# A change to a kernel

A Trainium2 kernel in raw Bass. Each change is traced through the code before it is run; then its result is given, and at the end why.

## The inputs

From the reference program:

~~~python
kernel_name = 'mk_hybrid_d1_jaxref_r8_64bb93'
~~~

The reference program's inputs, by name, type and shape:

~~~text
L0_attn_a_x: float32 [8, 512, 128]
L0_attn_a_Wq: float32 [128, 128]
L0_attn_a_Wk: float32 [128, 128]
L0_attn_a_Wv: float32 [128, 128]
L0_attn_a_Wb: float32 [16, 128]
L0_attn_a_Wo: float32 [128, 128]
L0_attn_a_conv_q: float32 [128, 4]
L0_attn_a_conv_k: float32 [128, 4]
L0_attn_a_conv_v: float32 [128, 4]
L0_attn_a_o_norm_w: float32 [8]
L0_attn_b_Wq: float32 [128, 128]
L0_attn_b_Wk: float32 [128, 128]
L0_attn_b_Wv: float32 [128, 128]
L0_attn_b_Wo: float32 [128, 128]
L0_attn_b_bo: float32 [128]
L0_ffn_Wg: float32 [128, 8]
L0_ffn_W1: float32 [8, 128, 256]
L0_ffn_W2: float32 [8, 256, 128]
~~~

## The kernel

This version passes the check below. Parts that the changes do not touch are left out, as marked.

~~~python
from contextlib import ExitStack
import concourse.bass as bass
from concourse import mybir
F32 = mybir.dt.float32
F32R = mybir.dt.float32r
ALU = mybir.AluOpType
ACT = mybir.ActivationFunctionType
AX_X = mybir.AxisListType.X
B, L, D = 8, 512, 128
H, HD = 16, 8
KC = 4
E, FF = 8, 256
EV = E // 2
CH = 64
NCH = L // CH
NT = B * CH
J = NT // 128
BS = 4
NB = CH // BS
O_GROUPS = ((0, 6), (6, 12), (12, NB))
PAIRS = BS * (BS - 1) // 2
FC = FF // 128
HV = HD + 1
# ... lines 24 to 26 left out
def due(count):
    return not isinstance(count, int) or count > 0
def held(eng, count):
    return count if isinstance(count, int) else eng.snap(eng.to_reg(count))
def bc(ap, axis, n):
    ap = ap.unsqueeze(axis)
    shape = list(ap.shape)
    shape[axis] = n
    return ap.to_broadcast(shape)
def build(nc, d, out):
    with ExitStack() as ctx:
        def sb(name, shape, dtype=F32):
            return ctx.enter_context(nc.sbuf_tensor(name, shape, dtype))
        def sem(name):
            return ctx.enter_context(nc.semaphore(name))
# ... lines 42 to 48 stand in the diff
        wtap_h = sb("wtap_h", [128, 3 * KC + 1, D], F32R)
        wtap_l = sb("wtap_l", [128, 3 * KC + 1, D], F32R)
# ... lines 51 to 60 left out
        w2 = sb("w2", [128, E, FC, D])
# ... lines 62 to 83 left out
        pin = sb("pin", [128, 2, HD, CH])
# ... lines 85 to 87 left out
        wv = sb("wv", [128, 2 * HD, CH])
# ... lines 89 to 92 left out
        prod = prod_mem[:].rearrange("p (n m e j) -> p n m e j", n=NB, m=HD, e=HV)
# ... lines 94 to 96 left out
        hist = hist_mem[:].rearrange("p (n m d s) -> p n m d s", n=NB + 1, m=HD, d=HD)
# ... lines 98 to 113 left out
        xf = sb("xf", [128, J, D])
        xfT = sb("xfT", [128, NT])
# ... lines 116 to 123 stand in the diff
        pick = sb("pick", [128, J, E])
        psum = sb("psum", [128, J])
        rsum = sb("rsum", [128, J])
        gate = sb("gate", [128, J, E])
        gate_now = sb("gate_now", [128, J, E])
# ... lines 129 to 150 left out
        lin_at = [slice(oq_size + NT * k, oq_size + NT * (k + 1)) for k in range(3)]
        lin = oq_mem[:, lin_at[0]].rearrange("p (j d) -> p j d", j=J)
        linT = oq_mem[:, lin_at[1]]
        x3 = oq_mem[:, lin_at[2]].rearrange("p (j d) -> p j d", j=J)
        bank = ctx.enter_context(nc.psum_tensor("bank", [128, 8, 512], F32))
        TB, QB, KB, MB, XB, ZB, YB = 0, 1, 2, 3, 4, 5, 7
        k_now = bank[:, TB, :].rearrange("p (d t) -> p d t", d=HD)
        nw = bank[:, YB, :].rearrange("p (d t) -> p d t", d=HD)
        def y_bank(e, wide):
            return YB if wide and e % 2 else XB
        s_qkv = nc.dram_tensor("s_qkv", [NCH, 3, B, D, CH], F32, kind="Internal").ap()
        s_beta = nc.dram_tensor("s_beta", [NCH, B, H, CH], F32, kind="Internal").ap()
        s_o = nc.dram_tensor("s_o", [B, H, HD, CH], F32, kind="Internal").ap()
# ... lines 164 to 175 left out
        beta_ready, silu_ready = sem("beta_ready"), sem("silu_ready")
        squared, norms, norm_max = sem("squared"), sem("norms"), sem("norm_max")
# ... lines 178 to 184 stand in the diff
        o_squared, o_norms, o_log = sem("o_squared"), sem("o_norms"), sem("o_log")
        o_rnorm, on_ready, o_projected = sem("o_rnorm"), sem("on_ready"), sem("o_projected")
# ... lines 187 to 190 left out
        routed, route, lsub_ready = sem("routed"), sem("route"), sem("lsub_ready")
        pexp_ready, gate_ready, gate_taken = sem("pexp_ready"), sem("gate_ready"), sem("gate_taken")
        z_ready, hid_ready, y_part = sem("z_ready"), sem("hid_ready"), sem("y_part")
        even_scaled, odd_scaled = sem("even_scaled"), sem("odd_scaled")
        added, odd_added = sem("added"), sem("odd_added")
# ... lines 196 to 204 left out
        x3_ready = sem("x3_ready")
        psum_inv = sem("psum_inv")
# ... lines 207 to 223 stand in the diff
        @block.sync
        def _(sp):
            def load_x(c):
                taken = held(sp, J * c)
                sp.wait_ge(go, 1)
                if due(taken):
                    sp.wait_ge(xn_ready, taken)
                sp.dma_start(x_in[:].rearrange("p j d -> p (j d)"), d["x"][c]).then_inc(x_loaded, 16)
            def pairs_out(c):
# ... lines 233 to 238 left out
                    sp.dma_start(s_qkv[c, z].rearrange("b p t -> p b t"),
                                 qkv[:, z, :].rearrange("p (b t) -> p b t", b=B)).then_inc(qkv_stored, 16)
# ... lines 241 to 251 stand in the diff
                                 s_qkv[c, z + 1].rearrange("b (h d) t -> (b h) (d t)", h=H)).then_inc(kv_loaded, 16)
                sp.dma_start(beta_p[:], s_beta[c].rearrange("b h t -> (b h) t")).then_inc(kv_loaded, 16)
            def q_in(c):
                last, matched, stored = held(sp, c), held(sp, 3 * c), held(sp, 16 * 4 * (c + 1))
                sp.wait_ge(go, 1)
                sp.wait_ge(qkv_stored, stored)
                if due(last):
                    sp.wait_ge(q_turned, last)
                    sp.wait_ge(qk_products, matched)
                sp.dma_start(q_p[:].rearrange("p d t -> p (d t)"),
                             s_qkv[c, 0].rearrange("b (h d) t -> (b h) (d t)", h=H)).then_inc(q_loaded, 16)
            def heads_out(c):
                last, this, stored = held(sp, c), held(sp, NG * (c + 1)), held(sp, 16 * (c + 1))
# ... lines 265 to 270 left out
                sp.wait_ge(o_stored, stored)
# ... lines 272 to 284 left out
            def load_mid(c):
                last, stored = held(sp, c), held(sp, 16 * (c + 1))
# ... lines 287 to 349 left out
        def _(pool):
# ... lines 351 to 362 left out
            tt = nc.gpsimd.tensor_tensor
            keys, values = wv[:, 0:HD], wv[:, HD:2 * HD]
            by_step = wv[:].rearrange("p f (n j) -> p f j n", j=BS)
            k_step = pin[:, 0].rearrange("p d (n j) -> p d j n", j=BS)
            q_step = q_p[:].rearrange("p d (n j) -> p d j n", j=BS)
            turned = q_t[:].rearrange("p (n j) d -> p n j d", j=BS)
            def delta_keys(c):
# ... lines 370 to 376 stand in the diff
                    last = tt(kk[:, :, FIRST[i]:FIRST[i + 1]], by_step[:, 0:HD, i + 1:], bc(k_step[:, :, i], 2, BS - 1 - i),
                              ALU.mult)
                    last.then_inc(pre, 1)
                tt(values, pin[:, 1], bc(beta_p[:], 1, HD), ALU.mult).then_inc(pre, 1)
            def delta_solve(c):
                base = PRE_OPS * c + 2 + BS - 1
                pool.wait_ge(kdot_ready, c + 1)
                for i in range(BS - 1):
                    part = wv_part[:, :, 0:BS - 1 - i]
                    pool.wait_ge(pre, base + 2 * i)
                    tt(part, bc(by_step[:, :, i], 2, BS - 1 - i), bc(kdot[:, FIRST[i]:FIRST[i + 1]], 1, 2 * HD), ALU.mult
                       ).then_inc(pre, 1)
                    pool.wait_ge(pre, base + 2 * i + 1)
                    tt(by_step[:, :, i + 1:], by_step[:, :, i + 1:], part, ALU.subtract).then_inc(pre, 1)
            def delta_queries(c):
# ... lines 392 to 395 left out
                tt(qk[:, :, 0], q_step[:, :, 0], k_step[:, :, 0], ALU.mult).then_inc(qk_products, 1)
                tt(qk[:, :, 1:3], bc(q_step[:, :, 1], 2, 2), k_step[:, :, 2:4], ALU.mult).then_inc(qk_products, 1)
                tt(qk[:, :, 3], q_step[:, :, 2], k_step[:, :, 3], ALU.mult).then_inc(qk_products, 1)
            def delta_outputs(c, g):
                first, end = O_GROUPS[g]
                n, at = slice(first, end), GROUP_OPS * (NG * c + g)
# ... lines 402 to 432 left out
            def step1(i, ahead=True, moe=True):
                if ahead:
                    delta_keys(i + 1)
                if not moe:
                    delta_outputs(i, 0)
                if ahead:
                    delta_solve(i + 1)
                if moe:
                    delta_outputs(i, 0)
                    moe_add(i - 2, 3)
                if ahead:
                    delta_queries(i + 1)
                delta_outputs(i, 1)
                if moe:
                    moe_add(i - 2, 5)
                    moe_finish(i - 2)
                delta_outputs(i, 2)
# ... lines 450 to 466 left out
        def _(act):
            def norm_rows(src, dst, neg_mean, square_sum, rstd, c, mean_ready, centred, squared, log, ready, done):
# ... lines 469 to 479 left out
                nc.scalar.activation(rstd[:], square_sum[:], ACT.Ln, bias=eps_ln[:], scale=1.0 / D).then_inc(log, 1)
                act.wait_ge(log, c + 1)
                nc.scalar.activation(rstd[:], rstd[:], ACT.Exp, scale=-0.5).then_inc(ready, 1)
                act.wait_ge(ready, c + 1)
                for j in range(J):
                    nc.scalar.activation(dst[:, j], dst[:, j], ACT.Copy, scale=rstd[:, j:j + 1]).then_inc(done, 1)
# ... lines 486 to 493 left out
            def lin_rstd(c):
# ... lines 495 to 497 left out
                nc.scalar.activation(rstd[:], rstd[:], ACT.Exp, scale=-0.5).then_inc(rstd_ready, 1)
            def delta_turn(c):
                act.wait_ge(q_loaded, 16 * (c + 1))
# ... lines 501 to 506 stand in the diff
                    act.wait_ge(projected, 4 * c)
                if not first:
                    for x in (xnT_h, xnT_l):
                        nc.scalar.copy(x[:, :, 0:KC - 1], x[:, :, CH:CH + KC - 1]).then_inc(halo_kept, 1)
                    act.wait_ge(halo_kept, 2 * c)
                nc.scalar.copy(xnT_h[:, :, KC - 1:], bank[:, tb, :].rearrange("p (b t) -> p b t", b=B)
                               ).then_inc(xnT_ready, 1)
            def prep_sigmoid(c, z):
                src = bank[:, (QB, KB, QB)[z], :]
                act.wait_ge(projected, 4 * c + z + 1)
                nc.scalar.activation(sig[:, z], src, ACT.Exp, scale=-1.0).then_inc(sig_exp, 1)
                act.wait_ge(sig_exp, 3 * c + z + 1)
                nc.scalar.activation(sig[:, z], sig[:, z], ACT.Ln, bias=one_col[:]).then_inc(sig_log, 1)
                act.wait_ge(sig_log, 3 * c + z + 1)
                nc.scalar.activation(sig[:, z], sig[:, z], ACT.Exp, scale=-1.0).then_inc(sig_ready, 1)
            def prep_beta(c):
# ... lines 523 to 525 left out
                nc.scalar.activation(beta_T[:], bank[0:H, KB, :], ACT.Exp, scale=-1.0).then_inc(beta_exp, 1)
# ... lines 527 to 529 left out
                nc.scalar.activation(beta_T[:], beta_T[:], ACT.Exp, scale=-1.0).then_inc(beta_ready, 1)
# ... lines 531 to 558 left out
            def moe_exp(n):
                act.wait_ge(lsub_ready, n + 1)
                nc.scalar.activation(pexp[:].rearrange("p j e -> p (j e)"), lsub[:].rearrange("p j e -> p (j e)"),
                                     ACT.Exp).then_inc(pexp_ready, 1)
            def moe_split(n):
                act.wait_ge(xfT_ready, n + 1)
                if due(FC * E * n):
                    act.wait_ge(z_ready, FC * E * n)
                nc.scalar.copy(xT_h[:], xfT[:]).then_inc(xT_ready, 1)
            def moe_expert(n, e):
                if due(E * n + e - 1):
                    act.wait_ge(y_part, E * n + e - 1)
                for f in range(FC):
                    act.wait_ge(z_ready, FC * (E * n + e) + f + 1)
                    nc.scalar.activation(hid[:, e % 2, f], bank[:, ZB + f, :], ACT.Relu).then_inc(hid_ready, 1)
# ... lines 574 to 579 left out
            def moe_scale(n, e, wide=True):
                act.wait_ge(y_part, E * n + e + 1)
                if e < 2:
                    act.wait_ge(gate_taken, n + 1)
                if e % 2 == 0:
                    if due(EV * n + e // 2):
                        act.wait_ge(added, EV * n + e // 2)
# ... lines 587 to 589 left out
                elif e > 3:
                    act.wait_ge(odd_added, EV * n + e // 2 - 1)
                for j in range(J):
                    last = nc.scalar.activation((x_odd if e == 1 else y_odd if e % 2 else y_even)[:, j],
# ... lines 594 to 615 stand in the diff
                if moe:
                    moe_expert(n, 3)
# ... lines 618 to 644 stand in the diff
                    prep_norm(c)
            def lin_xT(c):
# ... lines 647 to 649 left out
                nc.scalar.copy(linT, bank[:, TB, :]).then_inc(xnT_ready, 1)
# ... lines 651 to 669 left out
            def lin_outT(c):
                act.wait_ge(lin_transposed, c + 1)
                nc.scalar.copy(linT, bank[:, MB, :]).then_inc(linT_ready, 1)
# ... lines 673 to 677 left out
            nc.scalar.copy(wtap_h[:], wtap).then_inc(taps_split, 1)
# ... lines 679 to 685 left out
            prep_xnT(1, tb=TB)
            prep_norm(0)
            for z in range(3):
                prep_sigmoid(1, z)
            prep_beta(1)
            prep_square(1)
# ... lines 692 to 704 stand in the diff
                moe_scale(n - 1, 7)
                if lin:
                    lin_v(i)
                moe_expert(n, 1)
# ... lines 709 to 734 left out
                if pre:
                    lin_exp(i + 1)
                if lin:
                    moe_exp(n + 1)
                else:
                    moe_scale(n, 7)
# ... lines 741 to 747 stand in the diff
            moe_scale(n, 0)
            moe_scale(n, 1)
            moe_expert(n, 3)
            lin_xT(0)
            moe_scale(n, 2)
            moe_expert(n, 4)
# ... lines 754 to 773 left out
        def _(pe):
# ... lines 775 to 789 left out
            def prep_project(c, z):
                if z == 0:
                    pe.wait_ge(xnT_ready, c + 1)
                    pe.wait_ge(xnT_rest, c + 1)
                if z < 2:
                    if due(c):
                        pe.wait_ge(qk_ready, 2 * c)
                else:
                    pe.wait_ge(silu_ready, 3 * c + 1)
                split_matmul(bank[:, (QB, KB, QB)[z], :],
                             [(KC * z + k, slice(k, k + CH)) for k in range(KC)]).then_inc(projected, 1)
            def prep_beta(c):
                pe.wait_ge(silu_ready, 3 * c + 2)
                split_matmul(bank[:, KB, :], [(3 * KC, slice(KC - 1, KC - 1 + CH))]).then_inc(projected, 1)
# ... lines 804 to 810 left out
            def out_norms(c):
                pe.wait_ge(o_squared, c + 1)
                if due(c):
                    pe.wait_ge(routed, c)
                if due(c):
                    pe.wait_ge(lsub_ready, c)
                nc.tensor.matmul(bank[:, MB, :], ones_block[:], osq[:], start=True, stop=True).then_inc(o_norms, 1)
            def out_project(c):
                pe.wait_ge(on_ready, c + 1)
                for j in range(J):
                    last = nc.tensor.matmul(bank[:, MB, 128 * j:128 * j + 128], on[:, 128 * j:128 * j + 128], wo_n[:],
# ... lines 822 to 834 left out
            def moe_up(n, e):
                if e == 0:
                    pe.wait_ge(xT_ready, n + 1)
                    pe.wait_ge(xT_rest, n + 1)
                for f in range(FC):
                    if due(FC * (E * n + e - 1) + f + 1):
                        pe.wait_ge(hid_ready, FC * (E * n + e - 1) + f + 1)
                    part = slice(128 * f, 128 * f + 128)
                    nc.tensor.matmul(bank[:, ZB + f, :], w1_h[:, e, part], xT_h[:], start=True, stop=False)
                    nc.tensor.matmul(bank[:, ZB + f, :], w1_h[:, e, part], xT_l[:], start=False, stop=False)
                    nc.tensor.matmul(bank[:, ZB + f, :], w1_l[:, e, part], xT_h[:], start=False, stop=True
                                     ).then_inc(z_ready, 1)
            def moe_down(n, e, wide=True, first=False):
                pe.wait_ge(hid_ready, FC * (E * n + e + 1))
                if e % 2 == 0 and wide and not first:
                    pe.wait_ge(even_scaled, scaled_even(n) + e // 2)
                elif e % 2 == 0:
                    if due(EV * n + e // 2):
                        pe.wait_ge(odd_scaled, EV * n + e // 2)
                elif not wide:
                    pe.wait_ge(added, EV * n + e // 2 + 1)
                elif first:
                    pe.wait_ge(step, 4 * NB * NCH)
                elif due(EV * n + e // 2):
                    pe.wait_ge(odd_scaled, EV * n + e // 2)
                for j in range(J):
                    tokens = slice(128 * j, 128 * j + 128)
                    for f in range(FC):
                        last = nc.tensor.matmul(bank[:, y_bank(e, wide), tokens], hid[:, e % 2, f, tokens], w2[:, e, f],
                                                start=(f == 0), stop=(f == FC - 1))
                last.then_inc(y_part, 1)
            def moe_expert(n, e, wide=True, first=False):
                moe_up(n, e)
                if e >= 1:
# ... lines 869 to 896 stand in the diff
                if moe:
# ... lines 898 to 907 stand in the diff
                    moe_down(n, E - 1, wide=False)
# ... lines 909 to 911 left out
            prep_transpose(0, tb=TB)
# ... lines 913 to 931 left out
            def lin_project(c):
# ... lines 933 to 938 left out
                for b in range(B):
                    for par in range(2):
                        last = nc.tensor.matmul(bank[64 * par:64 * par + 64, TB, 64 * b:64 * b + 64],
                                                linT[:, CH * b:CH * b + CH], wv_b[:, par], start=True, stop=True)
                last.then_inc(v_projected, 1)
            def lin_ktok(c):
                pe.wait_ge(phi_ready, 3 * c + 2)
                pe.wait_ge(lsub_ready, NCH + c)
                for half in range(2):
                    if half == 1:
                        pe.wait_ge(v_ready, 2 * (c + 1))
                    for q in range(4):
                        b = 4 * half + q
                        last = nc.tensor.transpose(bank[:, (MB, TB)[half], 128 * q:128 * q + 128],
                                                   phi_k[:, b].rearrange("p r t -> p (r t)"), ident[:])
                    last.then_inc(k_transposed, 1)
            def lin_scores(c, j):
                if j == 0:
                    taken = held(pe, c + 1)
                    pe.wait_ge(go, 1)
                    pe.wait_ge(qbd_ready, taken)
# ... lines 960 to 1079 left out
        def _(dve):
            tt, ts, stt, red = (nc.vector.tensor_tensor, nc.vector.tensor_scalar, nc.vector.scalar_tensor_tensor,
# ... lines 1082 to 1090 left out
            def normed(dst, src, mvt, r, j, done):
                ts(dst[:, j], src[:, j], mvt[:, j, 0:1], r[:, j:j + 1], ALU.subtract, ALU.mult).then_inc(done, 1)
# ... lines 1093 to 1096 left out
            def prep_silu(c, z):
                dve.wait_ge(sig_ready, 3 * c + z + 1)
                if z == 0:
                    if due(16 * 4 * c):
                        dve.wait_ge(qkv_stored, 16 * 4 * c)
                tt(qkv[:, z], bank[:, (QB, KB, QB)[z], :], sig[:, z], ALU.mult).then_inc(silu_ready, 1)
            def prep_qk(c):
                dve.wait_ge(norm_ready, c + 1)
# ... lines 1105 to 1123 stand in the diff
                    if g and n == begin - 1 and not first:
# ... lines 1125 to 1137 stand in the diff
                red(hist[:, n + 1, :, :, BS], hist[:, n], AX_X, ALU.add).then_inc(step, 1)
            def delta_kdot(c):
                dve.wait_ge(pre, PRE_OPS * c + BS)
                red(kdot[:], kk[:].rearrange("p d k n -> p k n d"), AX_X, ALU.add).then_inc(kdot_ready, 1)
            def delta_qdot(c):
                dve.wait_ge(qk_products, 3 * (c + 1))
                red(qdot[:, 0], qk[:, :, 0].rearrange("p d n -> p n d"), AX_X, ALU.add).then_inc(qdot_ready, 1)
                red(qdot[:, 1:], qk[:, :, 1:].rearrange("p d k n -> p k n d"), AX_X, ALU.add).then_inc(qdot_plain, 1)
            def delta_qdot_sign(c):
                dve.wait_ge(qdot_plain, c + 1)
                ts(qdot[:, 1:], qdot[:, 1:], -1.0, None, ALU.mult).then_inc(qdot_ready, 1)
            def delta_sum(c, g):
                first, end = O_GROUPS[g]
                dve.wait_ge(o_part, GROUP_OPS * (NG * c + g + 1))
# ... lines 1152 to 1155 left out
                red(o_p[:, :, BS * first:BS * end].rearrange("p m t -> p t m"),
                    oq_mem[:, oq_size * (g % 2):oq_size * (g % 2) + (end - first) * BS * HD * (HD + 1)].rearrange(
                        "p (t m d) -> p t m d", m=HD, d=HD + 1), AX_X, ALU.add).then_inc(o_summed, 1)
            def out_on(c):
                dve.wait_ge(o_rnorm, c + 1)
                tt(on[:], o_T[:], bank[:, MB, :], ALU.mult).then_inc(on_ready, 1)
            def out_residual(c):
                dve.wait_ge(o_projected, c + 1)
                dve.wait_ge(xr_loaded, 16 * (c + 1))
                tt(x_r[:], x_r[:], bank[:, MB, :].rearrange("p (j d) -> p j d", j=J), ALU.add).then_inc(xr_ready, 1)
# ... lines 1166 to 1171 left out
            def moe_logits(n):
                dve.wait_ge(routed, n + 1)
                lp = bank[:, MB, 0:J * E].rearrange("p (j e) -> p j e", j=J)
                nc.vector.tensor_copy(logit[:], lp).then_inc(route, 1)
                red(lmax[:], lp, AX_X, ALU.max).then_inc(route, 1)
# ... lines 1177 to 1207 stand in the diff
                moe_ties(n)
                moe_ranks(n)
            def moe_gate(n):
                moe_pick(n)
                moe_pick_sum(n)
                moe_pick_inverse(n)
                moe_weights(n)
# ... lines 1215 to 1234 stand in the diff
                last.then_inc(added, 1)
            def moe_add(n, e, src=x2):
                dve.wait_ge(even_scaled, scaled_even(n) + e // 2 + 1)
                if e:
                    dve.wait_ge(added, EV * n + e // 2)
                elif due(EV * n):
                    dve.wait_ge(odd_added, EV * n)
                tt(x2[:], y_even[:], src if src is x3 else src[:], ALU.add).then_inc(added, 1)
            dve.wait_ge(prep_loaded, 16 * PREP_W)
            tt(wtap[:, 0:3 * KC].rearrange("p (z k) f -> p z k f", k=KC), bc(wqkv[:], 2, KC),
               wtap[:, 0:3 * KC].rearrange("p (z k) f -> p z k f", k=KC), ALU.mult).then_inc(taps_scaled, 1)
            dve.wait_ge(pool_ready, POOL_ALL)
            dve.wait_ge(taps_split, 1)
            tt(wtap_l[:], wtap, wtap_h[:].bitcast(F32), ALU.subtract).then_inc(taps_split, 1)
            def between(i, blk, gap, prep, out, moe, ahead):
# ... lines 1250 to 1303 stand in the diff
                    delta_products(i, blk, first)
                    between(i, blk, 0, prep, out, moe, ahead)
                    delta_u(i, blk)
                    between(i, blk, 1, prep, out, moe, ahead)
                    delta_outer(i, blk)
                    between(i, blk, 2, prep, out, moe, ahead)
                    delta_state(i, blk)
                    between(i, blk, 3, prep, out, moe, ahead)
# ... lines 1312 to 1321 left out
            tt(w1_l[:], w1, w1_h[:].bitcast(F32), ALU.subtract).then_inc(w1_split, 1)
            ts(wo_n[:], wo_a[:], onorm[:], None, ALU.mult).then_inc(taps_ready, 1)
# ... lines 1324 to 1370 left out
            def lin_state(c):
                dve.wait_ge(state_parts, c + 1)
                for k in range(3):
                    nb = min(3, B - 3 * k)
                    tt(dstate[:, 3 * k:3 * k + nb].rearrange("p b h e -> p b (h e)"),
                       bank[:, k, 0:nb * H * HV].rearrange("p (b f) -> p b f", b=nb),
                       bc(state_mask[:].rearrange("p h e -> p (h e)"), 1, nb), ALU.mult).then_inc(state_masked, 1)
                dve.wait_ge(state_masked, 3 * (c + 1))
                tt(state[:], state[:], dstate, ALU.add).then_inc(state_ready, 1)
            def lin_residual(c):
                dve.wait_ge(lin_projected, c + 1)
                dve.wait_ge(kept, c + 1)
                if due(c):
                    dve.wait_ge(added, EV * (NCH + c - 1) + 1)
                tt(x3, x_keep[:], bank[:, MB, :].rearrange("p (j d) -> p j d", j=J), ALU.add).then_inc(x3_ready, 1)
                dve.wait_ge(x3_ready, c + 1)
                stats(x3, bn6f, mvf, bnf_done, mvf_ready, c)
            def lin_keep(c):
                if due(c):
                    dve.wait_ge(x3_ready, c)
# ... lines 1391 to 1397 stand in the diff
                if lin:
                    lin_att(i, 1)
# ... lines 1400 to 1429 left out
                if pre:
                    lin_phi(i + 1)
# ... lines 1432 to 1440 stand in the diff
            lin_keep(0)
# ... lines 1442 to 1458 left out
def kernel(**inputs):
# ... lines 1460 to 1470 left out
    arrays = {
# ... lines 1472 to 1476 left out
        "onorm": np.tile(a("attn_a_o_norm_w"), H)[:, None],
# ... lines 1478 to 1480 left out
        "bo_rows": np.broadcast_to(a("attn_b_bo")[None], (128, D)),
        "wg": a("ffn_Wg"),
        "w1": a("ffn_W1").transpose(1, 0, 2),
        "w2": a("ffn_W2").reshape(E, FC, 128, D).transpose(2, 0, 1, 3),
# ... lines 1485 to 1491 stand in the diff
    arrays = {k: np.ascontiguousarray(v) for k, v in arrays.items()}
# ... lines 1493 to 1500 left out
~~~

## The check

Each version is built for the chip and then run in the instruction-level simulator with its race detector on. The run must end, and the outputs must be finite and agree with the reference within bounds. A version can fail by a data race, a semaphore race, a deadlock, NaN or inf, wrong values, a read of memory that it has not written, or a refusal by the build. The simulator fills memory that was never written with NaN and refuses most reads of bytes that still belong to an earlier tile.

## Change 1, to the kernel above

~~~diff
--- before.py
+++ after.py
@@ -42,7 +42,6 @@
         ident = sb("ident", [128, 128])
         ones_block = sb("ones_block", [128, 128])
         causal = sb("causal", [128, CH])
-        lower = sb("lower", [128, E, E])
         state_mask = sb("state_mask", [128, H, HV])
         head_mask = sb("head_mask", [128, HD])
         wqkv = sb("wqkv", [128, 3, D])
@@ -116,8 +115,9 @@
         logit = sb("logit", [128, J, E])
         lmax = sb("lmax", [128, J])
         lsub = sb("lsub", [128, J, E])
-        beaten = sb("beaten", [128, J, E, 2, E])
-        above, same = beaten[:, :, :, 0], beaten[:, :, :, 1]
+        beaten = sb("beaten", [128, J, E * E + E])
+        above = beaten[:, :, 0:E * E].rearrange("p j (e f) -> p j e f", e=E)
+        beside = beaten[:].rearrange("p j (b k) -> p j b k", b=EV)[:, :, :, E]
         rank = sb("rank", [128, J, E])
         chosen = sb("chosen", [128, J, E])
         pexp = sb("pexp", [128, J, E])
@@ -178,7 +178,7 @@
         norm_log, norm_ready, qk_ready = sem("norm_log"), sem("norm_ready"), sem("qk_ready")
         qkv_stored, kv_loaded, q_loaded = sem("qkv_stored"), sem("kv_loaded"), sem("q_loaded")
         pre, kdot_ready, q_turned = sem("pre"), sem("kdot_ready"), sem("q_turned")
-        taken, step, o_part = sem("taken"), sem("step"), sem("o_part")
+        taken, staged, step, o_part = sem("taken"), sem("staged"), sem("step"), sem("o_part")
         qk_products, qdot_plain, qdot_ready = sem("qk_products"), sem("qdot_plain"), sem("qdot_ready")
         oq_cleared, o_summed = sem("oq_cleared"), sem("o_summed")
         o_stored, o_loaded = sem("o_stored"), sem("o_loaded")
@@ -207,17 +207,17 @@
         WEIGHTS = [(ident[:], d["ident"]), (wqkv[:], d["wqkv"]), (wtap[:, 0:3 * KC], d["conv"]), (wtap[:, 3 * KC], d["wbeta"]),
                    (ones_block[:], d["ones_block"]),
                    (w1, d["w1"]), (wo_a[:], d["wo_a"]), (onorm[:], d["onorm"]), (wg[:], d["wg"]),
-                   (lower[:], d["lower"]), (w2[:], d["w2"]), (causal[:], d["causal"]),
+                   (w2[:], d["w2"]), (causal[:], d["causal"]),
                    (state_mask[:], d["state_mask"]), (head_mask[:], d["head_mask"]), (wqk_b[:], d["wqk_b"]),
                    (wv_b[:], d["wv_b"]), (wo_b[:], d["wo_b"]), (bo_rows[:], d["bo_rows"])]
         PREP_W = 5
         POOL_ALL = 10
-        TAKES = 4
+        HALF = CH // 2
         FIRST = [i * (BS - 1) - i * (i - 1) // 2 for i in range(BS)]
         PRE_OPS = 2 + (BS - 1) + 2 * (BS - 1)
         GROUP_OPS = BS + 5
         NG = len(O_GROUPS)
-        ROUTE_OPS = 8
+        ROUTE_OPS = 10
         def scaled_even(n):
             return EV * (n - NCH + 2)
         block = ctx.enter_context(nc.Block())
@@ -241,11 +241,11 @@
                 sp.dma_start(s_beta[c].rearrange("b h t -> h b t"),
                              beta_T[:].rearrange("h (b t) -> h b t", b=B)).then_inc(qkv_stored, 16)
             def pairs_in(c):
-                stored, last, matched = held(sp, 16 * 4 * (c + 1)), held(sp, TAKES * c), held(sp, 3 * c)
+                stored, last, matched = held(sp, 16 * 4 * (c + 1)), held(sp, 6 * c), held(sp, 3 * c)
                 sp.wait_ge(go, 1)
                 sp.wait_ge(qkv_stored, stored)
                 if due(last):
-                    sp.wait_ge(taken, last)
+                    sp.wait_ge(staged, last)
                     sp.wait_ge(qk_products, matched)
                 for z in range(2):
                     sp.dma_start(pin[:, z].rearrange("p d t -> p (d t)"),
@@ -370,7 +370,7 @@
                 base = PRE_OPS * c
                 pool.wait_ge(kv_loaded, 16 * 3 * (c + 1))
                 if due(c):
-                    pool.wait_ge(taken, TAKES * c)
+                    pool.wait_ge(staged, 6 * c)
                 tt(keys, pin[:, 0], bc(beta_p[:], 1, HD), ALU.mult).then_inc(pre, 1)
                 pool.wait_ge(pre, base + 1)
                 for i in range(BS - 1):
@@ -501,6 +501,20 @@
                 if due(c):
                     act.wait_ge(o_part, NG * GROUP_OPS * c)
                 nc.scalar.copy(q_t[:].rearrange("p t d -> p d t"), q_p[:]).then_inc(q_turned, 1)
+            def delta_stage(c, late):
+                if late:
+                    if due(c):
+                        act.wait_ge(step, 4 * NB * c - 1)
+                else:
+                    act.wait_ge(pre, PRE_OPS * (c + 1))
+                    if due(c):
+                        act.wait_ge(step, 4 * (NB * c - NB // 2) - 1)
+                t = slice(HALF * late, HALF * late + HALF)
+                n = slice(NB // 2 * late, NB // 2 * late + NB // 2)
+                nc.scalar.activation(nw[:, :, t], wv[:, 0:HD, t], ACT.Copy, scale=-1.0).then_inc(staged, 1)
+                nc.scalar.copy(prod[:, n, :, HD].rearrange("p n m j -> p m n j"),
+                               wv[:, HD:2 * HD, t].rearrange("p m (n j) -> p m n j", j=BS)).then_inc(staged, 1)
+                nc.scalar.copy(k_now[:, :, t], pin[:, 0, :, t]).then_inc(staged, 1)
             def prep_xnT(c, first=False, tb=KB):
                 act.wait_ge(xn_transposed, c + 1)
                 if due(4 * c):
@@ -594,22 +608,24 @@
                                                 bank[:, y_bank(e, wide), 128 * j:128 * j + 128], ACT.Copy,
                                                 scale=gate_now[:, j, e:e + 1])
                 last.then_inc((even_scaled, odd_scaled)[e % 2], 1)
-            def step1(i, prep=True, out=True, moe=True, tail=True):
+            def step1(i, prep=True, out=True, moe=True, tail=True, ahead=True):
                 c, o, n = i + 2, i - 1, i - 2
                 if moe:
                     moe_expert(n, 0)
                     if tail:
                         moe_scale(n - 1, 7, wide=False)
-                    moe_exp(n)
                     moe_expert(n, 1)
                 if prep:
                     prep_xn(c)
+                delta_stage(i, True)
                 if moe:
                     moe_expert(n, 2)
                 if prep:
                     prep_xnT(c)
                 if moe:
                     moe_scale(n, 1, wide=False)
+                if prep:
+                    prep_sigmoid(c, 0)
                 if out:
                     out_square(o)
                 delta_turn(i)
@@ -618,27 +634,29 @@
                 if out:
                     out_norm(o)
                 if prep:
-                    prep_sigmoid(c, 0)
+                    prep_sigmoid(c, 1)
                 if moe:
                     moe_expert(n, 4)
                     moe_scale(n, 3, wide=False)
-                if prep:
-                    prep_sigmoid(c, 1)
-                if moe:
-                    moe_expert(n, 5)
                 if out:
                     moe_xf(o)
                 if moe:
+                    moe_expert(n, 5)
+                if prep:
+                    prep_sigmoid(c, 2)
+                if ahead:
+                    delta_stage(i + 1, False)
+                if moe:
                     moe_expert(n, 6)
                     moe_scale(n, 5, wide=False)
-                if prep:
-                    prep_sigmoid(c, 2)
                 if out:
                     moe_xfT(o)
                     moe_split(o)
                 if prep:
                     prep_square(c)
                     prep_beta(c)
+                if out:
+                    moe_exp(o)
                 if moe:
                     moe_expert(n, 7)
                 if prep:
@@ -692,13 +710,14 @@
             act.wait_ge(w_loaded, 16 * (len(WEIGHTS) - PREP_W))
             nc.scalar.copy(w1_h[:], w1).then_inc(w1_split, 1)
             prep_norm(1)
+            delta_stage(0, False)
             step1(0, out=False, moe=False)
             step1(1, moe=False)
             step1(2, tail=False)
             with act.Fori(3, NCH - 2) as i:
                 step1(i)
             step1(NCH - 2, prep=False)
-            step1(NCH - 1, prep=False)
+            step1(NCH - 1, prep=False, ahead=False)
             def step2(i, lin=True, pre=True):
                 n = NCH + i - 1
                 moe_expert(n, 0)
@@ -741,7 +760,6 @@
             o, n = NCH - 1, NCH - 2
             moe_expert(n, 0)
             moe_scale(n - 1, 7, wide=False)
-            moe_exp(n)
             moe_expert(n, 1)
             lin_rstd(0)
             moe_expert(n, 2)
@@ -869,28 +887,29 @@
                     moe_down(n, e - 1, wide, first and e <= 2)
             def step1(i, prep=True, out=True, moe=True):
                 c, o, n = i + 2, i - 1, i - 2
-                for e in range(3):
-                    if moe:
-                        moe_expert(n, e, wide=False)
+                if moe:
+                    moe_expert(n, 0, wide=False)
+                    moe_expert(n, 1, wide=False)
+                    moe_up(n, 2)
                 if prep:
                     prep_transpose(c)
+                    prep_project(c, 0)
+                if moe:
+                    moe_down(n, 1, wide=False)
                 if out:
                     out_norms(o)
                 if moe:
                     moe_expert(n, 3, wide=False)
                 if prep:
-                    prep_project(c, 0)
-                if moe:
-                    moe_expert(n, 4, wide=False)
+                    prep_project(c, 1)
                 if out:
                     out_project(o)
-                if prep:
-                    prep_project(c, 1)
-                if moe:
-                    moe_expert(n, 5, wide=False)
+                if moe:
+                    moe_expert(n, 4, wide=False)
                 if prep:
                     prep_project(c, 2)
                 if moe:
+                    moe_expert(n, 5, wide=False)
                     moe_up(n, 6)
                 if out:
                     moe_transpose(o)
@@ -898,10 +917,10 @@
                     moe_down(n, 5, wide=False)
                 if prep:
                     prep_beta(c)
-                if moe:
-                    moe_expert(n, 7, wide=False)
                 if out:
                     moe_route(o)
+                if moe:
+                    moe_expert(n, 7, wide=False)
                 if prep:
                     prep_norms(c)
                 if moe:
@@ -1105,19 +1124,13 @@
                 stt(qkv[:, 0], qkv[:, 0], QSCALE, bank[:, QB, :], ALU.mult, ALU.mult).then_inc(qk_ready, 1)
                 tt(qkv[:, 1], qkv[:, 1], bank[:, KB, :], ALU.mult).then_inc(qk_ready, 1)
             def delta_take(c, first=False):
-                dve.wait_ge(pre, PRE_OPS * (c + 1))
-                if not first:
-                    dve.wait_ge(step, 4 * NB * c)
-                red(prod[:, :, :, HD].rearrange("p n m j -> p m n j"),
-                    wv[:, HD:2 * HD].rearrange("p m (n j) -> p m n j", j=BS).unsqueeze(4), AX_X, ALU.add).then_inc(taken, 1)
-                ts(nw, wv[:, 0:HD], -1.0, None, ALU.mult).then_inc(taken, 1)
                 if first:
                     nc.vector.memset(hist[:, 0, :, :, BS], 0.0).then_inc(taken, 1)
                 else:
+                    dve.wait_ge(step, 4 * NB * c)
                     dve.wait_ge(o_part, GROUP_OPS * (NG * (c - 1) + 1))
                     red(hist[:, 0, :, :, BS], hist[:, NB, :, :, BS].unsqueeze(3), AX_X, ALU.add).then_inc(taken, 1)
-                nc.vector.tensor_copy(k_now, pin[:, 0]).then_inc(taken, 1)
-                dve.wait_ge(taken, TAKES * (c + 1))
+                dve.wait_ge(taken, c + 1)
             def delta_products(c, n, first=False):
                 t = slice(BS * n, BS * n + BS)
                 for g, (begin, _) in enumerate(O_GROUPS):
@@ -1125,13 +1138,19 @@
                         dve.wait_ge(o_part, GROUP_OPS * (NG * (c - 1) + g + 1))
                 if n:
                     dve.wait_ge(step, 4 * (NB * c + n))
+                if n in (0, NB // 2):
+                    dve.wait_ge(staged, 6 * c + (4 if n else 1))
                 tt(prod[:, n, :, 0:HD], bc(hist[:, n, :, :, BS], 3, BS), bc(nw[:, :, t], 1, HD),
                    ALU.mult).then_inc(step, 1)
             def delta_u(c, n):
                 dve.wait_ge(step, 4 * (NB * c + n) + 1)
+                if n in (0, NB // 2):
+                    dve.wait_ge(staged, 6 * c + (5 if n else 2))
                 red(u[:, n], prod[:, n].rearrange("p m e j -> p m j e"), AX_X, ALU.add).then_inc(step, 1)
             def delta_outer(c, n):
                 dve.wait_ge(step, 4 * (NB * c + n) + 2)
+                if n in (0, NB // 2):
+                    dve.wait_ge(staged, 6 * c + (6 if n else 3))
                 tt(hist[:, n, :, :, 0:BS], bc(u[:, n], 2, HD), bc(k_now[:, :, BS * n:BS * n + BS], 1, HD), ALU.mult).then_inc(step, 1)
             def delta_state(c, n):
                 dve.wait_ge(step, 4 * (NB * c + n) + 3)
@@ -1177,31 +1196,38 @@
             def moe_above(n):
                 dve.wait_ge(route, ROUTE_OPS * n + 2)
                 lp = bank[:, MB, 0:J * E].rearrange("p (j e) -> p j e", j=J)
-                other, own = bc(logit[:], 2, E), bc(lp, 3, E)
-                tt(above, other, own, ALU.is_gt).then_inc(route, 1)
-                tt(same, other, own, ALU.is_equal).then_inc(route, 1)
+                tt(above, bc(logit[:], 2, E), bc(lp, 3, E), ALU.is_gt).then_inc(route, 1)
                 tt(lsub[:], lp, bc(lmax[:], 2, E), ALU.subtract).then_inc(lsub_ready, 1)
             def moe_ties(n):
-                dve.wait_ge(route, ROUTE_OPS * n + 4)
-                tt(same, same, bc(lower[:], 1, J), ALU.mult).then_inc(route, 1)
+                dve.wait_ge(route, ROUTE_OPS * n + 3)
+                lp = bank[:, MB, 0:J * E].rearrange("p (j e) -> p j e", j=J)
+                tt(above[:, :, 4:8, 0:4], bc(logit[:, :, 0:4], 2, 4), bc(lp[:, :, 4:8], 3, 4), ALU.is_ge).then_inc(route, 1)
+                for b in (0, 4):
+                    tt(above[:, :, b + 2:b + 4, b:b + 2], bc(logit[:, :, b:b + 2], 2, 2), bc(lp[:, :, b + 2:b + 4], 3, 2),
+                       ALU.is_ge).then_inc(route, 1)
+                tt(beside, logit[:, :, 0::2], lp[:, :, 1::2], ALU.is_ge).then_inc(route, 1)
             def moe_ranks(n):
-                dve.wait_ge(route, ROUTE_OPS * n + 5)
-                red(rank[:], beaten[:].rearrange("p j e k f -> p j e (k f)"), AX_X, ALU.add).then_inc(route, 1)
+                dve.wait_ge(route, ROUTE_OPS * n + 7)
+                red(rank[:], above, AX_X, ALU.add).then_inc(route, 1)
             def moe_pick(n):
                 dve.wait_ge(pexp_ready, n + 1)
-                dve.wait_ge(route, ROUTE_OPS * n + 6)
+                dve.wait_ge(route, ROUTE_OPS * n + 8)
                 stt(pick[:], rank[:], 1.5, pexp[:], ALU.is_lt, ALU.mult).then_inc(route, 1)
             def moe_pick_sum(n):
-                dve.wait_ge(route, ROUTE_OPS * n + 7)
+                dve.wait_ge(route, ROUTE_OPS * n + 9)
                 red(psum[:], pick[:], AX_X, ALU.add).then_inc(route, 1)
             def moe_pick_inverse(n):
-                dve.wait_ge(route, ROUTE_OPS * n + 8)
+                dve.wait_ge(route, ROUTE_OPS * n + 10)
                 nc.vector.reciprocal(rsum[:], psum[:]).then_inc(psum_inv, 1)
             def moe_weights(n):
                 dve.wait_ge(psum_inv, n + 1)
-                if due(n):
-                    dve.wait_ge(gate_taken, n)
+                dve.wait_ge(gate_taken, n)
                 tt(gate[:], pick[:], bc(rsum[:], 2, E), ALU.mult).then_inc(gate_ready, 1)
+            def moe_weights_now(n):
+                dve.wait_ge(psum_inv, n + 1)
+                if due(EV * n):
+                    dve.wait_ge(odd_scaled, EV * n)
+                tt(gate_now[:], pick[:], bc(rsum[:], 2, E), ALU.mult).then_inc(gate_taken, 1)
             def moe_rank(n):
                 moe_logits(n)
                 moe_above(n)
@@ -1215,20 +1241,20 @@
             def moe_split(n):
                 dve.wait_ge(xT_ready, n + 1)
                 tt(xT_l[:], xfT[:], xT_h[:].bitcast(F32), ALU.subtract).then_inc(xT_rest, 1)
-            def moe_take(n, late=False):
-                dve.wait_ge(gate_ready, n + 1)
-                if due(EV * n):
-                    dve.wait_ge(odd_scaled, EV * n)
-                if late:
-                    dve.wait_ge(even_scaled, scaled_even(n))
+            def moe_take(n):
+                dve.wait_ge(gate_ready, n - NCH + 2)
+                dve.wait_ge(odd_scaled, EV * n)
+                dve.wait_ge(even_scaled, scaled_even(n))
                 nc.vector.tensor_copy(gate_now[:], gate[:]).then_inc(gate_taken, 1)
                 dve.wait_ge(gate_taken, n + 1)
             def moe_mix(n, e):
                 dve.wait_ge(y_part, E * n + e + 1)
                 if e:
                     dve.wait_ge(added, EV * n + e // 2)
-                elif due(EV * n):
-                    dve.wait_ge(odd_added, EV * n)
+                else:
+                    dve.wait_ge(gate_taken, n + 1)
+                    if due(EV * n):
+                        dve.wait_ge(odd_added, EV * n)
                 for j in range(J):
                     last = stt(x2[:, j], bank[:, XB, 128 * j:128 * j + 128], gate_now[:, j, e:e + 1],
                                (x2 if e else x_r)[:, j], ALU.mult, ALU.add)
@@ -1250,54 +1276,50 @@
                 c, o, n = i + 2, i - 1, i - 2
                 at = (blk, gap)
                 if prep:
-                    if at == (3, 2):
+                    if at == (1, 3):
                         prep_xnT_rest(c)
-                    elif out and at in ((7, 0), (9, 2), (13, 2)):
-                        prep_silu(c, (7, 9, 13).index(blk))
-                    elif not out and at in ((5, 2), (8, 0), (10, 0)):
-                        prep_silu(c, (5, 8, 10).index(blk))
+                    elif at in ((5, 0), (7, 3), (11, 0)):
+                        prep_silu(c, (5, 7, 11).index(blk))
                     elif at == (15, 3):
                         prep_qk(c)
                 if moe:
-                    if at == (0, 0):
-                        moe_ranks(n)
-                    elif at == (0, 1):
-                        moe_pick(n)
-                    elif at == (0, 2):
-                        moe_pick_sum(n)
-                    elif at == (0, 3):
-                        moe_pick_inverse(n)
-                    elif at == (1, 0):
-                        moe_weights(n)
-                    elif at == (1, 1):
-                        moe_take(n)
-                    elif at in ((2, 2), (6, 0), (9, 0), (14, 1)):
-                        moe_mix(n, 2 * (2, 6, 9, 14).index(blk))
-                if ahead and at == ((5, 0) if moe else (8, 2)):
+                    if at == (0, 3):
+                        moe_weights_now(n)
+                    elif at in ((1, 0), (6, 1), (10, 1), (14, 0)):
+                        moe_mix(n, 2 * (1, 6, 10, 14).index(blk))
+                if ahead and at == (4, 2):
                     delta_kdot(i + 1)
-                if at == (4, 2):
+                if at == (3, 0):
                     delta_qdot(i)
-                elif at == (4, 3):
+                elif at == (3, 1):
                     delta_qdot_sign(i)
-                elif at == (13, 0):
+                elif at == (12, 0):
                     delta_sum(i, 0)
                 if out:
-                    if at == (1, 3):
+                    if at == (1, 2):
                         delta_sum(o, 1)
-                    elif at == (2, 0):
+                    elif at == (2, 1):
                         delta_sum(o, 2)
                     elif at == (5, 2):
                         out_on(o)
-                    elif at == (7, 2):
+                    elif at == (7, 1):
                         out_residual(o)
+                    elif at == (12, 3):
+                        moe_split(o)
+                    elif at == (13, 2):
+                        moe_logits(o)
+                    elif at == (13, 3):
+                        moe_above(o)
+                    elif at == (14, 1):
+                        moe_ties(o)
                     elif at == (14, 3):
-                        moe_split(o)
+                        moe_ranks(o)
+                    elif at == (15, 0):
+                        moe_pick(o)
                     elif at == (15, 1):
-                        moe_logits(o)
+                        moe_pick_sum(o)
                     elif at == (15, 2):
-                        moe_above(o)
-                    elif at == (15, 3):
-                        moe_ties(o)
+                        moe_pick_inverse(o)
             def step1(i, prep=True, out=True, moe=True, ahead=True, first=False):
                 delta_take(i, first)
                 for blk in range(NB):
@@ -1391,7 +1413,7 @@
                 tt(x_keep[:], x_b[:], bc(bo_rows[:], 1, J), ALU.add).then_inc(kept, 1)
             def step2(i, lin=True, pre=True, src=x3):
                 n = NCH + i - 1
-                moe_take(n, late=True)
+                moe_take(n)
                 if lin:
                     lin_att(i, 0)
                 moe_add(n, 0, src)
@@ -1432,9 +1454,7 @@
                 if lin:
                     moe_gate(n + 1)
             o, n = NCH - 1, NCH - 2
-            moe_ranks(n)
-            moe_gate(n)
-            moe_take(n)
+            moe_weights_now(n)
             lin_pre(0)
             delta_sum(o, 1)
             lin_xn(0)
@@ -1485,7 +1505,6 @@
         "ident": np.eye(128, dtype=f),
         "ones_block": (p[:, None] // HD == p[None] // HD).astype(f),
         "causal": (p[:, None] % CH <= np.arange(CH)[None]).astype(f),
-        "lower": np.broadcast_to((np.arange(E)[None] < np.arange(E)[:, None]).astype(f), (128, E, E)),
         "state_mask": np.broadcast_to((p[:, None, None] // HD == np.arange(H)[None, :, None]), (128, H, HV)).astype(f),
         "head_mask": (p[:, None] // HD % HD == np.arange(HD)[None]).astype(f),
     }
~~~

### Trace

1. The diff in order:
   - `lower` is dropped. `beaten` becomes [128, J, 72] with views `above` and `beside`. Semaphore `staged` is added, `TAKES` gives way to `HALF` = 32, and `ROUTE_OPS` goes from 8 to 10.
   - SP `pairs_in` and Pool `delta_keys` wait on `staged` 6c.
   - ACT gains `delta_stage`, which writes `nw` (bank YB = 7), `prod[..., HD]` and `k_now` (bank TB = 0). ACT `step1` is reordered, and `moe_exp(o)` moves to the end of the step.
   - PE `step1` is reordered.
   - DVE `delta_take` keeps only the hist column. The products, u and outer ops wait on `staged`.
   - Ties are rewritten with `is_ge` reads of `lp` (bank MB = 3). `moe_weights_now` writes `gate_now`, `moe_take` is only late, and the `between` slots move.
   - The `lower` input array is dropped.

2. Do the tie views name the right cells? `beside` uses b = 4, k = 18, index 8, giving flat 8, 26, 44, 62. These are (1,0), (3,2), (5,4), (7,6) at 8e+f. The blocks add 16 + 4 + 4 pairs, so with `beside` all 28 pairs with f < e are covered. Each block has partition plus three free dims. Values come out right.

3. Route counts: logits 2, above 3, ties 4 more to 7, ranks 8, pick 9, sum 10. The waits are 2, 3, 7, 8, 9, 10. `ROUTE_OPS` = 10 agrees.

4. Does `gate_now` race? `moe_weights_now(n)` waits `odd_scaled` 4n. ACT's scale(n-1,7) follows `y_part` of expert 7. That follows PE's wait `added, EV * n + e // 2 + 1`, so mix(n-1,6) is also finished. `moe_mix(n,0)` waits `gate_taken` n+1. For n = NCH-2 = 6 the total reaches 7, and `moe_weights(7)` waits for 7. `moe_take(7)` waits `gate_ready` 1, the first `moe_weights`. These counts close.

5. `staged` counts: stage(0,False) gives 1..3, stage(0,True) 4..6, stage(1,False) 7..9. Products(0) waits 6c+1, u 6c+2, outer 6c+3; at block 8 they wait 6c+4, +5, +6. `delta_keys(1)` overwrites `wv` only after 6. The numbers match on first, middle and last trips.

6. Same-address reuse: stage(i+1,False) waits step 4(16i+8)-1. That is outer(7) of step i complete, so `nw`, `prod` and `k_now` of blocks 0..7 are consumed. Late stage(i) waits 64i-1, outer(15) of step i-1. `wv` and `pin` arrive through the `pre` wait. No byte overlap remains here.

7. Are the banks kept apart? `nw` is [d=8, t=64] over all of bank 7, and `k_now` is all of bank 0. Halves split by t lie in the same bank for each d.
   - Step 0: stage(0,False) raises `staged` to 3. DVE passes products(0) with `wait_ge(staged, 6*c + 1)` and reads `bc(nw[:, :, t], 1, HD)` for blocks 0..7 with no `staged` wait above 6c+3.
   - ACT goes through `prep_xn(2)` and then `delta_stage(0, True)`, which for c = 0 waits on nothing (`if due(c)`). It writes `nw[:, :, 32:64]` in bank 7 and `k_now[:, :, 32:64]` in bank 0.
   - Nothing orders that write against DVE reads of bank 7 in products(0..1), nor the `k_now` write against outer(0..1) in bank 0.

8. Middle trip, i = 3: stage(4,False) is released at step 4·56-1 = 223. DVE then runs products(8) of step 3, whose `staged` wait of 22 was met by late stage(3). It reads `nw[:, :, 32:36]` while ACT may write `nw[:, :, 0:32]`. Late stage(3) waits only step 191 and runs beside DVE blocks 0 and 1. The Trainium skill's PSUM page says a ScalarE write with a VectorE read on one bank and quadrant collides even at disjoint columns, and the chip does not arbitrate. The previous version had DVE write and read both buffers, so its own queue kept these accesses on one engine. This is a bank conflict unless some unseen wait orders every pair. The printed `delta_products` and `delta_stage` bodies are whole and have none.

9. Does the new `lp` read in `moe_ties` outlive its guard? PE `out_norms` waits `lsub_ready` c, raised by `moe_above`, before ties reads bank MB. In step1, `o_squared` depends on a later `delta_sum` on DVE, which follows ranks' wait on ties, so it closes. In step 2, `lin_ktok(c)` waits `phi_ready` and `lsub_ready` NCH+c and then transposes into MB. Those incs can precede `moe_ties` if `lin_phi` is issued before `moe_rank`. The placing of `moe_rank` is left out, so this stays a second possible race.

10. Deadlock walk at a middle trip:
    - PE does up(n,2), transpose(c), project(c,0), down(n,1). Project needs ACT `prep_xnT(c)`, which follows expert(n,2), released by up(n,2) and down(n,0). It also needs DVE slot (1,3), after mix(n,0).
    - Down(n,1) needs mix(n,0) at (1,0), which precedes it.
    - stage(i+1,False) needs Pool's solve, fed by kdot at (4,2), and DVE block 7. Pool's keys need late stage(i), early in ACT's order.
    - Pick at (15,0) needs `moe_exp(o)`, fed by above at (13,3). No printed cycle appears.

11. Operands: ACT writes fp32 into PSUM and SBUF with partition plus at most three free dims, and `scale=-1.0` is an immediate. `pre` covers the production of `wv`. Legality raises nothing.

12. Weighing: values, counts and progress hold. The unordered ACT writes against DVE reads in banks 7 and 0 start in the first step and recur in every step. The MB read after `lsub_ready` is a weaker second case of the same class. A race report, as a PSUM bank conflict, is the expected first failure. The remaining doubt is whether the detector tracks banks or only bytes.

Verdict before the run: it fails with a data race (chance of passing: 24 in 100).

### Result

The version failed with a data race.

~~~text
PsumBankConflict: PSUM bank conflict (core 0): Activation WRITE(bank) and the earlier DVE READ(bank) both use PSUM bank 7, partitions 0-31, and nothing orders them: the earlier instruction is DVE instruction #23 and engine Activation is only synchronized with DVE instructions through #13.
Prior Instruction I-5380 : DVE TensorTensor wait:S[step]>=4 out=[dt.float32@prod_mem_set+288:[[4608, 128], [36, 8], [1, 32]]] in=[dt.float32@hist_mem_set+324:[[5440, 128], [5, 64], [0, 4]], dt.float32@bank_set+3588:[[4096, 128], [0, 8], [64, 8], [1, 4]]] op=AluOpType.mult  update:S[step]++1
Current Instruction I-1107 : ACT Activation out=[dt.float32@bank_set+3616:[[4096, 128], [64, 8], [1, 32]]] in=[dt.float32@wv_set+32:[[1024, 128], [64, 8], [1, 32]], 0, -1, 0] func=ActivationFunctionType.Copy  update:S[staged]++1
~~~

## Trying a fix

Trace step 7 found it: late `delta_stage(0, True)` writes `nw` in bank 7, unordered with DVE #23, `delta_products` of block 8 n = 1. A repair needs one bank per half, both buffers inside, and a full-stage wait. Step 9's MB read is closed too.

~~~diff
--- before.py
+++ after.py
@@ -155,6 +155,7 @@
         bank = ctx.enter_context(nc.psum_tensor("bank", [128, 8, 512], F32))
         TB, QB, KB, MB, XB, ZB, YB = 0, 1, 2, 3, 4, 5, 7
-        k_now = bank[:, TB, :].rearrange("p (d t) -> p d t", d=HD)
-        nw = bank[:, YB, :].rearrange("p (d t) -> p d t", d=HD)
+        halves = [bank[:, b, :].rearrange("p (z d t) -> p z d t", z=2, d=HD) for b in (YB, TB)]
+        nw = [h[:, 0] for h in halves]
+        k_now = [h[:, 1] for h in halves]
         def y_bank(e, wide):
             return YB if wide and e % 2 else XB
@@ -512,8 +513,8 @@
                 t = slice(HALF * late, HALF * late + HALF)
                 n = slice(NB // 2 * late, NB // 2 * late + NB // 2)
-                nc.scalar.activation(nw[:, :, t], wv[:, 0:HD, t], ACT.Copy, scale=-1.0).then_inc(staged, 1)
+                nc.scalar.activation(nw[int(late)], wv[:, 0:HD, t], ACT.Copy, scale=-1.0).then_inc(staged, 1)
                 nc.scalar.copy(prod[:, n, :, HD].rearrange("p n m j -> p m n j"),
                                wv[:, HD:2 * HD, t].rearrange("p m (n j) -> p m n j", j=BS)).then_inc(staged, 1)
-                nc.scalar.copy(k_now[:, :, t], pin[:, 0, :, t]).then_inc(staged, 1)
+                nc.scalar.copy(k_now[int(late)], pin[:, 0, :, t]).then_inc(staged, 1)
             def prep_xnT(c, first=False, tb=KB):
                 act.wait_ge(xn_transposed, c + 1)
@@ -1133,5 +1134,6 @@
                 dve.wait_ge(taken, c + 1)
             def delta_products(c, n, first=False):
-                t = slice(BS * n, BS * n + BS)
+                late, at = divmod(n, NB // 2)
+                t = slice(BS * at, BS * at + BS)
                 for g, (begin, _) in enumerate(O_GROUPS):
                     if g and n == begin - 1 and not first:
@@ -1140,6 +1142,6 @@
                     dve.wait_ge(step, 4 * (NB * c + n))
                 if n in (0, NB // 2):
-                    dve.wait_ge(staged, 6 * c + (4 if n else 1))
-                tt(prod[:, n, :, 0:HD], bc(hist[:, n, :, :, BS], 3, BS), bc(nw[:, :, t], 1, HD),
+                    dve.wait_ge(staged, 6 * c + (6 if n else 3))
+                tt(prod[:, n, :, 0:HD], bc(hist[:, n, :, :, BS], 3, BS), bc(nw[late][:, :, t], 1, HD),
                    ALU.mult).then_inc(step, 1)
             def delta_u(c, n):
@@ -1152,5 +1154,6 @@
                 if n in (0, NB // 2):
                     dve.wait_ge(staged, 6 * c + (6 if n else 3))
-                tt(hist[:, n, :, :, 0:BS], bc(u[:, n], 2, HD), bc(k_now[:, :, BS * n:BS * n + BS], 1, HD), ALU.mult).then_inc(step, 1)
+                late, at = divmod(n, NB // 2)
+                tt(hist[:, n, :, :, 0:BS], bc(u[:, n], 2, HD), bc(k_now[late][:, :, BS * at:BS * at + BS], 1, HD), ALU.mult).then_inc(step, 1)
             def delta_state(c, n):
                 dve.wait_ge(step, 4 * (NB * c + n) + 3)
@@ -1198,5 +1201,4 @@
                 lp = bank[:, MB, 0:J * E].rearrange("p (j e) -> p j e", j=J)
                 tt(above, bc(logit[:], 2, E), bc(lp, 3, E), ALU.is_gt).then_inc(route, 1)
-                tt(lsub[:], lp, bc(lmax[:], 2, E), ALU.subtract).then_inc(lsub_ready, 1)
             def moe_ties(n):
                 dve.wait_ge(route, ROUTE_OPS * n + 3)
@@ -1207,4 +1209,5 @@
                        ALU.is_ge).then_inc(route, 1)
                 tt(beside, logit[:, :, 0::2], lp[:, :, 1::2], ALU.is_ge).then_inc(route, 1)
+                tt(lsub[:], lp, bc(lmax[:], 2, E), ALU.subtract).then_inc(lsub_ready, 1)
             def moe_ranks(n):
                 dve.wait_ge(route, ROUTE_OPS * n + 7)
~~~

Each half's `nw` and `k_now` fill 2 * 8 * 32 = 512 words, exactly one bank. The `step` waits end DVE's reads of it before ACT refills it; `staged` 3 or 6 ends ACT's writes before `delta_products` reads. `lsub_ready` now follows every `lp` read and still precedes `moe_pick`, so no cycle appears. No SBUF is added. Left-out uses of banks 0 and 7, or a race that the first report hid, remain the risk. Chance of passing: 77 in 100.

The patched version passed the check.

The run confirms that one bank per half, with the full-stage wait, clears the report; it was not made on a chip. It cures the fault but gives up the overlap of the `prod` copy with products(0) and products(8), leaving the `staged` waits in `delta_u` and `delta_outer` redundant. "block 8 n = 1" is wrong: the read is block 1. "A repair needs one bank per half" is too strong: waits that order the two engines' accesses to one bank would also do, and the full-stage wait is needed only because `nw` and `k_now` of a half now share a bank and the `k_now` copy is the last of the stage. The `lsub_ready` hunk rests on left-out lines, is not proven alone and delays `moe_exp`.

## Why change 1 failed

The deciding rule is the message's bank check and the Trainium skill's PSUM page. That page measured ScalarE writes against VectorE reads in one bank and quadrant, disjoint columns included, as a hardware error, so a chip would be exposed whenever the accesses overlap in time (this kernel on a chip: not run). Before the change DVE wrote both buffers in `delta_take` and read them itself, so one queue held them.

The trace in hindsight. Steps 7 and 8 decided it, and both hold.

Recounted: 4·56-1 = 223, 64·3-1 = 191 and 6·3+4 = 22 all hold.

The doubt in step 12, banks or only bytes, is settled: the check tracks banks.

Step 9's second fault rests on the left-out placing of `moe_rank`, and neither result tests it. The patched version rules it out for either placing: `lsub_ready` is now raised by the last `lp` read, after `moe_ties`' comparisons, so `lin_ktok` cannot pass before them. Step 10's absence of a cycle also leans on partly printed Pool code; the patched version ran to the end with the same order of Pool's work.

To carry over. When writes to a PSUM buffer move to another engine and are split into halves, check that halves which the two engines may access at the same time lie in different banks (or quadrants), since disjoint columns do not separate ACT from DVE. Where they share a bank and quadrant, check that a wait orders every access of one engine against those of the other, whichever buffer in the bank each names.
